# A change to a kernel

A Trainium2 kernel in raw Bass. Each change is traced through the code before it is run; then its result is given, and at the end why.

## The inputs

The reference program's inputs, by name, type and shape:

~~~text
L0_attn_x: float32 [8, 256, 128]
L0_attn_Wq: float32 [128, 128]
L0_attn_bq: float32 [128]
L0_attn_Wk: float32 [128, 128]
L0_attn_bk: float32 [128]
L0_attn_Wv: float32 [128, 128]
L0_attn_bv: float32 [128]
L0_attn_Wo: float32 [128, 128]
L0_attn_bo: float32 [128]
L0_ffn_router_w: float32 [8, 128]
L0_ffn_router_bias: float32 [8]
L0_ffn_sw1: float32 [128, 256]
L0_ffn_sw3: float32 [128, 256]
L0_ffn_sw2: float32 [256, 128]
L0_ffn_ew1: float32 [8, 128, 128]
L0_ffn_ew2: float32 [8, 128, 128]
~~~

## The kernel

This version passes the check below. Parts that the changes do not touch are left out, as marked.

~~~python
from contextlib import ExitStack
import numpy as np
import concourse.bass as bass
from concourse import mybir
F32 = mybir.dt.float32
F32R = mybir.dt.float32r
ALU = mybir.AluOpType
ACT = mybir.ActivationFunctionType
AX = mybir.AxisListType
P = 128
NB, S = 8, 256
H, HD = 16, 8
TOK = NB * S
NTILE = TOK // P
GT = 512
NG = TOK // GT
TPG = GT // P
QT = S // P
NT = 4
HPS = 4
NHALF = NB * NT * QT
NMAX = 3
NE = 8
PIECES = 16
NSH = 2
NSHARED = NG * NSH
SHARED = range(NE, NE + NSHARED)
NUNITS = NG * (NSH + NE)
NHB = 4
VW = HD + 1
ROWS = 32
COPIES = ((1, 0, 0), (0, 0, 1))
NC = 4
WARM = 10
SHIFT_D = (0, 4)
NDIRECT = 2 * NT
SCALE = float(np.float32(1.0) / np.sqrt(np.float32(HD)))
EPS = 1e-5
SPLIT = 512 + NE * P
W1, W3, E1, W2, E2, RW = 0, 256, 512, 512 + NE * P, 512 + NE * P + 256, 512 + 2 * NE * P + 256
WCOLS = RW + NE
class Slot:
    def __init__(self, s=None, m=None):
        self.s, self.m, self.pv, self.jobs = s, m, [], []
def lay_out_slots():
    slots = [Slot() for _ in range(14)]
    for n in range(12):
        slots[n + 2].m = n
    for n, job in ((0, ("first", 0)), (0, ("first", 1)), (0, ("high", 0)), (1, ("first", 2)),
                   (2, ("first", 3)), (2, ("first", 4)), (3, ("first", 5)), (4, ("first", 6)), (5, ("first", 7)), (7, ("k", 1)),
                   (8, ("v", 1)), (8, ("store", (1, 1))), (9, ("q", 1)), (9, ("store", (1, 0))), (10, ("shift", 0)),
                   (10, ("v", 0)), (11, ("k", 2)), (12, ("q", 2)), (12, ("split rw", 0))):
        slots[n].jobs.append(job)
    at, m = {}, 12
    for s in range(NHALF):
        slot = at[s] = Slot(s, m if m < NHALF else None)
        m += 1
        if s >= 2:
            slot.pv.append(s - 2)
        slots.append(slot)
    for s in range(NHALF, NHALF + NUNITS + 12):
        at[s] = Slot()
        slots.append(at[s])
    for p in (NHALF - 2, NHALF - 1):
        at[p + 2].pv.append(p)
    def put(s, *jobs):
        at[s].jobs += jobs
    put(0, ("store", (2, 1)), ("store", (2, 0)), ("load w", 0))
    put(1, ("bo", 0))
    for n in range(NG):
        put(2 + 2 * n, ("add bo", n))
    put(4, ("v", 2))
    for n, job in ((8, ("k", 3)), (9, ("store", (3, 1))), (10, ("q", 3)), (12, ("store", (3, 0))), (13, ("v", 3))):
        put(n, job)
    for n in range(PIECES):
        put(18 + 2 * n, ("split w", n))
    for b in range(1, NB):
        slot = next(n for n in range(len(slots)) if slots[n].m == 8 * b + 7) + 1
        slots[slot].jobs.insert(0, ("shift", b))
    route = (("route0", 1), ("sig", 2), ("route1", 3), ("route2", 4), ("route3", 6), ("rank", 8), ("route4", 9), ("den", 10),
             ("route5", 11))
    for b in range(NB - 1):
        first = 8 * (b + 1)
        for kind, n in (("norm", 2), ("attT", 3), ("wo", 4), ("y", 5), ("yT", 8)):
            put(first + n, (kind, b))
        if b < NB - 2:
            put(first + 9, ("router", b))
        if b % 2:
            for kind, n in route:
                put(first + 9 + n, (kind, b // 2))
            if b // 2 < 2:
                put(first + 22, ("combT", b - 1))
                put(first + 23, ("combT", b))
                put(first + 25, ("load gates", b // 2))
    for u in range(NUNITS):
        put(NHALF + u, ("unit", u))
        put(NHALF + u + 2, ("down", u))
    for n, job in ((2, ("norm", NB - 1)), (4, ("attT", NB - 1)), (5, ("wo", NB - 1)), (5, ("y", NB - 1)), (8, ("router", NB - 2)),
                   (9, ("combT", 4)), (10, ("yT", NB - 1)), (10, ("combT", 5)), (11, ("router", NB - 1)), (12, ("load gates", 2)),
                   (24, ("combT", NB - 2)), (25, ("combT", NB - 1)), (26, ("load gates", 3))):
        put(NHALF + n, job)
    for kind, n in route:
        put(NHALF + 11 + n, (kind, NG - 1))
    for g in range(NG):
        s = NHALF + last_of(g)
        for f, (group, _, _) in enumerate(FIN):
            if group == g:
                put(s + 3, ("accT", f))
                put(s + 4, ("finT", f))
                put(s + 8, ("norm2", f))
    for slot in slots:
        slot.jobs += [("rstd2", n) for kind, n in slot.jobs if kind == "finT"]
    return slots
def group_of(u):
    if u in SHARED:
        return divmod(u - SHARED.start, NSH)
    e = u if u < NE else u - NSHARED
    return e // NE, NSH + e % NE
def first_of(g):
    return min(u for u in range(NUNITS) if group_of(u)[0] == g)
def last_of(g):
    return max(u for u in range(NUNITS) if group_of(u)[0] == g)
FIN = [(g, 0, TPG) for g in range(NG - 1)] + [(NG - 1, t, t + TPG // 2) for t in (0, TPG // 2)]
def build_layer(nc, x, x_t, w_attn, w_first, b_first, b_rows, w_ffn, out):
    ctx = ExitStack()
    with ctx:
        def sb(name, shape, dt=F32):
            return ctx.enter_context(nc.sbuf_tensor(name, shape, dt))
        def sem(name):
            return ctx.enter_context(nc.semaphore(name))
        gate_dram = nc.dram_tensor("gate_scratch", (NG, NE, GT), F32, kind="Internal").ap()
        wa_all = sb("wa", [P, 4 * P + 3])
        wa = wa_all[:, 0:4 * P].rearrange("p (w d) -> p w d", w=4)
        bqkv = wa_all[:, 4 * P:]
        brow = sb("brow", [P, P + NE])
        bo_all = sb("bo_all", [P, P])
        wf = sb("wf", [P, RW])
        rw = sb("rw", [P, NE])
        wf_hi = sb("wf_hi", [P, SPLIT], F32R)
        wf_lo = sb("wf_lo", [P, SPLIT], F32R)
        rw_parts = sb("rw_parts", [P, 2, NE], F32R)
        ident = sb("ident", [P, P])
        earlier = sb("earlier", [P, NE, NE])
        minus_half = sb("minus_half", [P, TPG])
        first_cols = sb("first_cols", [P, 4 * NT + 2])
        b1, b1_low, low_rows = first_cols[:, 0:2 * NT], first_cols[:, 2 * NT:4 * NT], first_cols[:, 4 * NT:]
        xs = sb("xs", [P, NTILE, P])
        yt_hi = sb("yt_hi", [P, TOK], F32R)
        yt_lo = sb("yt_lo", [P, TOK], F32R)
        xt = sb("xt", [P, TOK])
        qstack = sb("qstack", [P, NT, TOK], F32R)
        kstack = sb("kstack", [P, NT, TOK], F32R)
        stacks = (qstack, kstack)
        gates_mem = sb("gates_mem", [P, 2, NE * GT])
        qk = gates_mem[:, 0, 0:2 * GT].rearrange("p (i t) -> p i t", i=2)
        parts = [gates_mem[:, 1, n * 4 * GT:(n + 1) * 4 * GT].rearrange("p (i h t) -> p i h t", i=2, h=2).bitcast(F32R)
                 for n in range(2)]
        v = sb("v", [P, NTILE * H // 2, 3 * VW])
        v_parts = v[:, :, :].rearrange("p n (k w) -> p n k w", k=3)
        top = sb("top", [P, HPS, NT, QT])
        top_parts = sb("top_parts", [P, 2, HPS, 2, NT, QT], F32R)
        top_rows = sb("top_rows", [2 * NT * HPS, 2, S], F32R)
        probs_mem = sb("probs_mem", [P, 2 * HPS * QT * S])
        probs = probs_mem[:, :].rearrange("p (n j q) -> p n j q", n=2, j=HPS)
        w1 = probs_mem[:, 0:2 * NT * P].rearrange("p (t i d) -> p t i d", t=NT, i=2)
        first_high, first_raw = (probs_mem[:, 2 * NT * P + n * 4 * S:2 * NT * P + (n + 1) * 4 * S].rearrange(
            "p (n i t) -> p n i t", n=2, i=2) for n in range(2))
        att_raw = sb("att_raw", [P, 2, 2, S])
        rsum = sb("rsum", [P, QT * H // 2, 2])
        att = sb("att", [P, QT, P])
        att_t = sb("att_t", [P, S])
        res1 = sb("res1", [P, QT, P])
        stats1 = sb("stats1", [P, QT, 6])
        mv1 = sb("mv1", [P, QT, 2])
        rstd1 = sb("rstd1", [P, QT])
        expl = sb("expl", [P, TPG, NE])
        sig = sb("sig", [P, TPG, NE])
        sel = sb("sel", [P, TPG, NE])
        diff = sb("diff", [P, TPG, NE, NE])
        tie = sb("tie", [P, TPG, NE, NE])
        rank = sb("rank", [P, TPG, NE])
        mask = sb("mask", [P, TPG, NE])
        picked = sb("picked", [P, TPG, NE])
        den = sb("den", [P, TPG])
        den_ok = sb("den_ok", [P, TPG])
        den_inv = sb("den_inv", [P, TPG])
        equal_share = sb("equal_share", [P, TPG])
        comb = sb("comb", [P, TPG, NE])
        comb_t = sb("comb_t", [NE, 2, S])
        hid = sb("hid", [P, NHB, GT])
        acc_t = xt[:, 0:GT]
        res2 = xt[:, GT:2 * GT].rearrange("p (t d) -> p t d", t=TPG)
        act_out = xt[:, 2 * GT:].rearrange("p (n t) -> p n t", n=2)
        stats2 = sb("stats2", [P, TPG, 6])
        mv2 = sb("mv2", [P, TPG, 2])
        rstd2 = sb("rstd2", [P, TPG])
        ring = [ctx.enter_context(nc.psum_tensor(f"ring{i}", [P, 512], F32)) for i in range(2)]
        max_bank = [ctx.enter_context(nc.psum_tensor(f"max_bank{i}", [P, 512], F32)) for i in range(NMAX)]
        pv_bank = ctx.enter_context(nc.psum_tensor("pv_bank", [P, 512], F32))
        misc_bank = ctx.enter_context(nc.psum_tensor("misc_bank", [P, 512], F32))
        sum_bank = ctx.enter_context(nc.psum_tensor("sum_bank", [P, 512], F32))
        first_bank = [ring[0], ring[1], pv_bank, sum_bank]
        acc_bank = [sum_bank] + max_bank
        xt_loaded = [sem(f"xt_loaded{n}") for n in range(NG + 1)]
        stack_set = sem("stack_set")
        x_loaded, wa_loaded, brow_loaded, rw_loaded, wf_loaded = (
            sem("x_loaded"), sem("wa_loaded"), sem("brow_loaded"), sem("rw_loaded"), sem("wf_loaded"))
        w1_loaded = [sem(f"w1_loaded{n}") for n in range(3)]
        first_cols_loaded = sem("first_cols_loaded")
        ident_set, earlier_set, v_ones_set = sem("ident_set"), sem("earlier_set"), sem("v_ones_set")
        first_proj, first_read, first_dve, first_pool = sem("first_proj"), sem("first_read"), sem("first_dve"), sem("first_pool")
        qk_hi_made, qk_lo_made = sem("qk_hi_made"), sem("qk_lo_made")
        stack_stored = [[sem(f"stack_stored{u}_{i}") for i in range(2)] for u in range(NG)]
        shift_loaded = [sem(f"shift_loaded{i}") for i in range(2)]
        max_scores, max_taken, top_split = sem("max_scores"), sem("max_taken"), sem("top_split")
        scores_made, probs_made, pv_made, pv_taken = sem("scores_made"), sem("probs_made"), sem("pv_made"), sem("pv_taken")
        misc_made, misc_act, misc_dve = sem("misc_made"), sem("misc_act"), sem("misc_dve")
        dve_chain, pool_chain = sem("dve_chain"), sem("pool_chain")
        xb_made, stats_made, y_made, yt_hi_made = sem("xb_made"), sem("stats_made"), sem("y_made"), sem("yt_hi_made")
        route_dve, route_pool = sem("route_dve"), sem("route_pool")
        gate_stored = [sem(f"gate_stored{i}") for i in range(2)]
        gates_loaded = [sem(f"gates_loaded{i}") for i in range(2)]
        rw_split, w_hi_made, w_split = sem("rw_split"), sem("w_hi_made"), sem("w_split")
        up_made, act_made, sh_read, hid_dve, down_made = (
            sem("up_made"), sem("act_made"), sem("sh_read"), sem("hid_dve"), sem("down_made"))
        acc_taken, fin_stats, fin_rstd, fin_out = sem("acc_taken"), sem("fin_stats"), sem("fin_rstd"), sem("fin_out")
        out_stored = sem("out_stored")
        slots = lay_out_slots()
        tail = next(n for n, slot in enumerate(slots) if ("unit", 0) in slot.jobs)
        TAKER = {"k": "act", "q": "act", "v": "act", "bo": "dve", "shift": "act", "norm": "dve", "attT": "act", "wo": "dve",
                 "yT": "dve", "router": "act", "combT": "act", "third": "hid", "finT": "dve"}
        def taker(u):
            return TAKER[u[0]]
        uses, bank_of, before = [], {}, {}
        latest, rotation = {}, 0
        early_bank = {("v", 1): (ring[1], 6), ("v", 0): (pv_bank, 7)}
        for n, slot in enumerate(slots):
            banks = ([misc_bank, sum_bank] if n < tail else [misc_bank, max_bank[2]] if n < tail + 3
                     else [misc_bank, pv_bank, max_bank[2]] if n < tail + 14 else [misc_bank, pv_bank])
            for kind, u in slot.jobs:
                use = ("third", u) if kind == "unit" and u in SHARED else (kind, u)
                if use[0] not in TAKER:
                    continue
                uses.append(use)
                if use in early_bank:
                    bank_of[use] = early_bank[use][0]
                    continue
                bank = banks[rotation % len(banks)]
                rotation += 1
                before[use], bank_of[use], latest[bank.name] = latest.get(bank.name), bank, use
        made = {u: sum(w[0] != "third" for w in uses[:i + 1]) for i, u in enumerate(uses)}
        taken = {u: sum(taker(w) == taker(u) for w in uses[:i + 1]) for i, u in enumerate(uses)}
        staged = [u for u in uses if u[0] in ("q", "k")]
        ring_uses = []
        for slot in slots:
            if slot.s is not None:
                ring_uses += [("scores", 2 * slot.s), ("scores", 2 * slot.s + 1)]
            ring_uses += [job for job in slot.jobs if job[0] == "unit"]
        ring_at = {use: n for n, use in enumerate(ring_uses)}
        def s_heads(s):
            return (0, 1) if s % 2 == 0 else (2, 3)
        def m_heads(m):
            return (2, 3) if m % 2 == 0 else (0, 1)
        def ring_of(use):
            return ring[ring_at[use] % 2]
        def misc_of(u):
            return bank_of[u]
        def wait_hid(eng, u):
            eng.wait_ge(hid_dve, u + 1)
        def wait_taken(eng, u):
            if taker(u) == "hid":
                wait_hid(eng, u[1])
            else:
                eng.wait_ge({"act": misc_act, "dve": misc_dve}[taker(u)], taken[u])
        def wait_bank(eng, u):
            if u in early_bank:
                eng.wait_ge(first_read, early_bank[u][1])
            elif before[u] is not None:
                wait_taken(eng, before[u])
            elif bank_of[u] in max_bank:
                eng.wait_ge(max_taken, 2 * NHALF)
            elif bank_of[u] is pv_bank:
                eng.wait_ge(pv_taken, 2 * NB)
            elif bank_of[u] is sum_bank:
                eng.wait_ge(first_read, NDIRECT)
        def wait_stored(eng, u):
            for i in range(2):
                eng.wait_ge(stack_stored[u][i], 16 * len(COPIES[i]) * NT)
        def wait_first(eng, n):
            eng.wait_ge(*((first_dve, 1) if n == 0 else (first_pool, n)))
        def copy_rows(eng, u, i):
            k = staged.index(("qk"[i], u))
            eng.wait_ge(stack_set, 2)
            for c in sorted(range(len(COPIES[i])), key=lambda c: COPIES[i][c]):
                part = COPIES[i][c]
                eng.wait_ge(qk_lo_made if part else qk_hi_made, k + 1)
                for t in range(NT):
                    eng.dma_start(stacks[i][c:P:NC, t, tokens(u)].bitcast(F32),
                                  parts[u % 2][ROWS * t:ROWS * (t + 1), i, part, :].bitcast(F32)).then_inc(
                                      stack_stored[u][i], 16)
        def link(eng, chain, count, ins):
            count[0] += 1
            ins.then_inc(chain, 1)
            eng.wait_ge(chain, count[0])
        def tokens(g):
            return slice(g * GT, (g + 1) * GT)
        def tiles(g):
            return slice(g * TPG, (g + 1) * TPG)
        block = ctx.enter_context(nc.Block())
        @block.sync
        def _(sp):
# ... lines 312 to 314 left out
            for n, cols in enumerate(x_cols):
                if n == 2:
                    sp.wait_ge(first_proj, 3)
                sp.dma_start(xt[:, cols], x_t[:, cols]).then_inc(xt_loaded[n], 16)
                if n == 0:
                    sp.dma_start(first_cols[:, :], b_first).then_inc(first_cols_loaded, 16)
# ... lines 321 to 324 left out
            for slot in slots:
                for kind, n in slot.jobs:
                    if kind == "load w":
                        sp.dma_start(wf[:, :], w_ffn[:, 0:RW]).then_inc(wf_loaded, 16)
                    if kind == "load gates":
# ... lines 330 to 339 left out
                        sp.dma_start(gates_mem[:, n % 2, :], src.to_broadcast([P, NE * GT])).then_inc(gates_loaded[n % 2], 16)
                    if kind == "store" and n != (1, 0):
                        copy_rows(sp, *n)
                    if kind == "combT":
# ... lines 344 to 353 left out
        def _(pool):
            cnt = [0]
            def chain(ins):
                link(pool, pool_chain, cnt, ins)
# ... lines 358 to 369 left out
            for slot in slots:
                for kind, n in slot.jobs:
# ... lines 372 to 383 left out
                    if kind == "first" and n:
# ... lines 385 to 389 left out
                        ins.then_inc(first_pool, 1)
                    if kind == "store" and n == (1, 0):
                        copy_rows(pool, *n)
                    if kind in ("q", "k"):
# ... lines 394 to 398 left out
                        pool.tensor_tensor(part[:, i, 1, :], qk[:, i, :], part[:, i, 0, :].bitcast(F32),
                                           ALU.subtract).then_inc(qk_lo_made, 1)
                    if kind == "add bo":
                        if n == 0:
                            wait_taken(pool, ("bo", 0))
                            pool.wait_ge(x_loaded, 16 * NG)
                        pool.tensor_tensor(xs[:, tiles(n), :], xs[:, tiles(n), :],
                                           bo_all[:, None, :].to_broadcast([P, TPG, P]), ALU.add).then_inc(xb_made, 1)
                    if kind == "y":
                        pool.wait_ge(stats_made, n + 1)
                        chain(pool.tensor_scalar(rstd1[:, :], mv1[:, :, 1], EPS, None, ALU.add))
                        chain(pool.tensor_tensor(rstd1[:, :], rstd1[:, :], minus_half[:, 0:QT], ALU.pow))
                        for t in range(QT):
# ... lines 412 to 414 left out
                    if kind == "rstd2":
                        pool.wait_ge(fin_stats, n + 1)
                        t = slice(*FIN[n][1:])
                        chain(pool.tensor_scalar(rstd2[:, t], mv2[:, t, 1], EPS, None, ALU.add))
                        pool.tensor_tensor(rstd2[:, t], rstd2[:, t], minus_half[:, t], ALU.pow).then_inc(fin_rstd, 1)
                    if kind == "route0":
                        wait_taken(pool, ("router", 2 * n + 1))
                        pool.tensor_scalar(expl[:, :, :], expl[:, :, :], 1.0, None, ALU.add).then_inc(route_pool, 1)
                    if kind == "route1":
                        pool.wait_ge(route_dve, 3 * n + 1)
                        chain(pool.tensor_tensor(sel[:, :, :], sig[:, :, :],
                                                 brow[:, None, P:].to_broadcast([P, TPG, NE]), ALU.add))
                        for t in range(TPG):
                            ins = pool.tensor_tensor(diff[:, t, :, :], sel[:, t, None, :].to_broadcast([P, NE, NE]),
# ... lines 429 to 435 left out
                    if kind == "route3":
# ... lines 437 to 439 left out
                        pool.tensor_tensor(diff[:, :, :, :], diff[:, :, :, :], tie[:, :, :, :],
                                           ALU.add).then_inc(route_pool, 1)
                    if kind == "route4":
                        pool.wait_ge(route_dve, 3 * n + 2)
                        chain(pool.tensor_scalar(mask[:, :, :], rank[:, :, :], 1.5, None, ALU.is_lt))
                        pool.tensor_tensor(picked[:, :, :], mask[:, :, :], sig[:, :, :], ALU.mult).then_inc(route_pool, 1)
                    if kind == "route5":
                        pool.wait_ge(route_dve, 3 * n + 3)
                        chain(pool.tensor_scalar(den_ok[:, :], den[:, :], 1e-9, None, ALU.is_gt))
                        chain(pool.tensor_scalar(equal_share[:, :], den_ok[:, :], -0.5, 0.5, ALU.mult, ALU.add))
                        chain(pool.tensor_tensor(den_inv[:, :], den_inv[:, :], den_ok[:, :], ALU.mult))
                        chain(pool.tensor_tensor(picked[:, :, :], picked[:, :, :],
# ... lines 452 to 454 left out
                        if n:
                            pool.wait_ge(misc_made, made["combT", 2 * n - 1])
                        pool.tensor_tensor(comb[:, :, :], picked[:, :, :], mask[:, :, :], ALU.add).then_inc(route_pool, 1)
        @block.scalar
        def _(act):
# ... lines 460 to 561 left out
        def _(dve):
            cnt = [0]
            def chain(ins):
                link(dve, dve_chain, cnt, ins)
            dve.memset(kstack[:, :, GT:].bitcast(F32), 1.0).then_inc(stack_set, 1)
            for slot in slots:
# ... lines 568 to 572 left out
                    for r in range(2):
                        dve.wait_ge(max_scores, 2 * m + r + 1)
                        dve.tensor_reduce(top[:, m_heads(m)[r], t, :],
                                          max_bank[(2 * m + r) % NMAX][:, :].rearrange("p (h k) -> p h k", h=2),
                                          AX.X, ALU.max).then_inc(max_taken, 1)
                    if m % 8 == 7:
                        dve.wait_ge(max_taken, 2 * m + 2)
                        if b >= 2:
                            dve.wait_ge(misc_made, made["shift", b - 2])
                        tops = top[:, :, :, :].rearrange("p j t q -> p j (t q)")
                        hi, lo = (top_parts[:, b % 2, :, n, :, :].rearrange("p j t q -> p j (t q)") for n in range(2))
                        chain(dve.tensor_scalar(hi, tops, -1.0, None, ALU.mult))
                        dve.scalar_tensor_tensor(out=lo, in0=tops, scalar=-1.0, in1=hi.bitcast(F32), op0=ALU.mult,
                                                 op1=ALU.subtract).then_inc(top_split, 1)
                for kind, b in slot.jobs:
                    if kind in TAKER:
                        misc = misc_of((kind, b))
                    if kind == "high":
                        dve.wait_ge(first_read, b + 1)
                        for i in range(2):
                            ins = dve.scalar_tensor_tensor(out=stacks[i][:, b, 0:S], in0=first_bank[b][:, i * S:(i + 1) * S],
                                                           scalar=b1[:, i * NT + b:i * NT + b + 1], in1=first_high[:, b % 2, i, :],
                                                           op0=ALU.add, op1=ALU.subtract)
                        ins.then_inc(first_dve, 1)
                    if kind == "bo":
                        dve.wait_ge(brow_loaded, 16)
                        dve.wait_ge(misc_made, made[kind, b])
                        dve.tensor_tensor(bo_all[:, :], misc[:, 0:P], brow[:, 0:P], ALU.add).then_inc(misc_dve, 1)
                    if kind == "norm":
                        dve.wait_ge(misc_made, made[kind, b])
                        heads = misc[:, :].rearrange("p (n r) -> p n r", r=32)[:, :, 0:2 * VW].rearrange(
                            "p n (k w) -> p n k w", k=2)
                        chain(dve.reciprocal(rsum[:, :, :], heads[:, :, :, HD]))
                        dve.tensor_tensor(att[:, :, :].rearrange("p t (n k d) -> p (t n) k d", k=2, d=HD), heads[:, :, :, 0:HD],
                                          rsum[:, :, :, None].to_broadcast([P, QT * H // 2, 2, HD]),
                                          ALU.mult).then_inc(misc_dve, 1)
                    if kind == "wo":
                        dve.wait_ge(misc_made, made[kind, b])
                        dve.wait_ge(xb_made, b // 2 + 1)
                        if b:
                            dve.wait_ge(y_made, b)
                        dve.tensor_tensor(res1[:, :, :], misc[:, 0:S].rearrange("p (t d) -> p t d", t=QT),
                                          xs[:, QT * b:QT * b + QT, :], ALU.add).then_inc(misc_dve, 1)
                        wait_taken(dve, (kind, b))
                        for t in range(QT):
                            ins = dve.bn_stats(stats1[:, t, :], res1[:, t, :])
                        chain(ins)
                        for t in range(QT):
                            ins = dve.bn_aggr(mv1[:, t, :], stats1[:, t, :])
                        ins.then_inc(stats_made, 1)
                    if kind == "yT":
                        dve.wait_ge(yt_hi_made, b + 1)
                        dve.tensor_tensor(yt_lo[:, b * S:(b + 1) * S], misc[:, 0:S],
                                          yt_hi[:, b * S:(b + 1) * S].bitcast(F32), ALU.subtract).then_inc(misc_dve, 1)
                    if kind == "sig":
                        dve.wait_ge(route_pool, 4 * b + 1)
                        dve.reciprocal(sig[:, :, :], expl[:, :, :]).then_inc(route_dve, 1)
                    if kind == "rank":
                        dve.wait_ge(route_pool, 4 * b + 2)
                        dve.tensor_reduce(rank[:, :, :], diff[:, :, :, :], AX.X, ALU.add).then_inc(route_dve, 1)
                    if kind == "den":
                        dve.wait_ge(route_pool, 4 * b + 3)
                        chain(dve.tensor_reduce(den[:, :], picked[:, :, :], AX.X, ALU.add))
                        chain(dve.tensor_scalar(den_inv[:, :], den[:, :], 1e-9, None, ALU.add))
                        dve.reciprocal(den_inv[:, :], den_inv[:, :]).then_inc(route_dve, 1)
                    if kind == "unit":
                        g, n = group_of(b)
                        dve.wait_ge(act_made, b + 1)
                        if b >= NHB:
                            dve.wait_ge(down_made, b - NHB + 1)
                        if n < NSH:
                            dve.scalar_tensor_tensor(out=act_out[:, b % 2, :], in0=act_out[:, b % 2, :], scalar=1.0,
                                                     in1=ring_of((kind, b))[:, :], op0=ALU.add, op1=ALU.mult).then_inc(sh_read, 1)
                            dve.wait_ge(sh_read, b - SHARED.start + 1)
                            dve.scalar_tensor_tensor(out=hid[:, b % NHB, :], in0=act_out[:, b % 2, :], scalar=0.5,
                                                     in1=misc_of(("third", b))[:, :], op0=ALU.mult, op1=ALU.mult).then_inc(hid_dve, 1)
                        else:
                            dve.wait_ge(gates_loaded[g % 2], 16 * (g // 2 + 1))
                            e = n - NSH
                            dve.tensor_tensor(hid[:, b % NHB, :], act_out[:, b % 2, :], gates_mem[:, g % 2, e * GT:(e + 1) * GT],
                                              ALU.mult).then_inc(hid_dve, 1)
                    if kind == "finT":
                        g, t0, t1 = FIN[b]
                        dve.wait_ge(misc_made, made[kind, b])
                        if g and t0 == 0:
                            dve.wait_ge(fin_out, g)
                        dve.tensor_tensor(res2[:, t0:t1, :], misc[:, t0 * P:t1 * P].rearrange("p (t d) -> p t d", d=P),
                                          xs[:, g * TPG + t0:g * TPG + t1, :], ALU.add).then_inc(misc_dve, 1)
                        wait_taken(dve, (kind, b))
                        for t in range(t0, t1):
                            ins = dve.bn_stats(stats2[:, t, :], res2[:, t, :])
                        chain(ins)
                        for t in range(t0, t1):
                            ins = dve.bn_aggr(mv2[:, t, :], stats2[:, t, :])
                        ins.then_inc(fin_stats, 1)
                    if kind == "norm2":
                        g, t0, t1 = FIN[b]
                        dve.wait_ge(fin_rstd, b + 1)
                        for t in range(t0, t1):
                            ins = dve.tensor_scalar(xs[:, g * TPG + t, :], res2[:, t, :], mv2[:, t, 0:1],
                                                    rstd2[:, t:t + 1], ALU.subtract, ALU.mult)
                        ins.then_inc(fin_out, 1)
        @block.tensor
        def _(pe):
            mm = nc.tensor.matmul
            def three(out_ap, w_hi, w_lo, m_hi, m_lo, first, last):
                mm(out_ap, w_lo, m_hi, start=first, stop=False)
                mm(out_ap, w_hi, m_lo, start=False, stop=False)
                return mm(out_ap, w_hi, m_hi, start=False, stop=last)
            def wait_ring(use):
                if ring_at[use] < 2:
                    return
                kind, n = ring_uses[ring_at[use] - 2]
                if kind == "scores":
                    pe.wait_ge(probs_made, n + 1)
                elif n in SHARED:
                    pe.wait_ge(sh_read, n - SHARED.start + 1)
                else:
                    pe.wait_ge(act_made, n + 1)
            def scores(s, r, kt):
                (b, t), j = divmod(s // 2, NT), s_heads(s)[r]
                rows, k = slice(ROWS * j, ROWS * (j + 1)), b * S + kt * P
                ins = mm(ring_of(("scores", 2 * s + r))[:, kt * S:(kt + 1) * S], kstack[rows, t, k:k + P],
                         qstack[rows, t, b * S:(b + 1) * S], start=True, stop=True)
                if kt == QT - 1:
                    ins.then_inc(scores_made, 1)
            def maxima(m, r, qt):
                (b, t), j = divmod(m // 2, NT), m_heads(m)[r]
                rows, q = slice(ROWS * j, ROWS * (j + 1)), b * S + qt * P
                ins = mm(max_bank[(2 * m + r) % NMAX][:, qt * S:(qt + 1) * S], qstack[rows, t, q:q + P],
                         kstack[rows, t, b * S:(b + 1) * S], start=True, stop=True)
                if qt == QT - 1:
                    ins.then_inc(max_scores, 1)
            def times_v(p):
                (b, t), kt = divmod(p // 2, NT), p % 2
                n, k = divmod(t, 2)
                if p == 0:
                    pe.wait_ge(v_ones_set, 2)
                if t == 0 and kt == 0 and b % 2 == 0:
                    wait_taken(pe, ("v", b // 2))
                if p % 4 == 0 and p:
                    pe.wait_ge(pv_taken, p // 4)
                pe.wait_ge(probs_made, 4 * (p // 2 + 1))
                for j in range(HPS):
                    ins = mm(pv_bank[32 * j:32 * j + 2 * VW, 0:S],
                             v[:, (QT * b + kt) * H // 2 + HPS * n + j, k * VW:(k + 2) * VW],
                             probs[:, p // 2 % 2, j, kt * S:(kt + 1) * S], start=p % 4 == 0, stop=p % 4 == 3)
                ins.then_inc(pv_made, 1)
            pe.wait_ge(ident_set, 1)
            for _ in range(WARM):
                mm(pv_bank[:, 0:P], ident[:, :], ident[:, :], start=True, stop=True)
            for slot in slots:
                s, m = slot.s, slot.m
                if s is not None and s % 8 == 0:
                    pe.wait_ge(shift_loaded[s // 8 % 2], 16 * (s // 16 + 1))
                    if s == 0:
                        pe.wait_ge(first_read, NDIRECT)
                        wait_taken(pe, ("v", 1))
                if m is not None:
                    if m < 2 * NDIRECT and m % 2 == 0:
                        wait_first(pe, m // 2)
                    if m % 16 == 0 and m:
                        wait_stored(pe, m // 16)
                    if m == 16:
                        pe.wait_ge(stack_set, 2)
                for r in range(2):
                    if s is not None:
                        wait_ring(("scores", 2 * s + r))
                    if m is not None and 2 * m + r >= NMAX:
                        pe.wait_ge(max_taken, 2 * m + r - NMAX + 1)
                    for t in range(QT):
                        if s is not None:
                            scores(s, r, t)
                        if m is not None:
                            maxima(m, r, t)
                for p in slot.pv:
                    times_v(p)
                for kind, b in slot.jobs:
                    if kind in TAKER:
                        misc = misc_of((kind, b))
                        wait_bank(pe, (kind, b))
                    if kind == "first":
                        batch, t = divmod(b, NT)
                        if t == 0:
                            pe.wait_ge(xt_loaded[batch], 16)
                        if b < 3:
                            pe.wait_ge(w1_loaded[b], 16)
                        if b >= 4:
                            wait_first(pe, b - 4)
                        for i in range(2):
                            ins = mm(first_bank[b % 4][:, i * S:(i + 1) * S], w1[:, t, i, :], xt[:, batch * S:(batch + 1) * S],
                                     start=True, stop=True)
                        ins.then_inc(first_proj, 1)
                    if kind in ("q", "k"):
                        if (kind, b) == staged[0]:
                            pe.wait_ge(wa_loaded, 16)
                        if kind == "k":
                            pe.wait_ge(xt_loaded[b + 1], 16)
                        mm(misc[:, :], wa[:, "qk".index(kind), :], xt[:, tokens(b)], start=True, stop=True).then_inc(misc_made, 1)
                    if kind == "v":
                        for t in range(TPG):
                            ins = mm(misc[:, t * P:(t + 1) * P], xt[:, (b * TPG + t) * P:(b * TPG + t + 1) * P], wa[:, 2, :],
                                     start=True, stop=True)
                        ins.then_inc(misc_made, 1)
                    if kind == "bo":
                        mm(misc[:, 0:P], bqkv[:, 2:3].to_broadcast([P, P]), wa[:, 3, :], start=True, stop=True).then_inc(misc_made, 1)
                    if kind == "shift":
                        pe.wait_ge(top_split, b + 1)
                        for t in range(QT):
                            ins = nc.tensor.transpose(
                                misc[0:2 * NT * HPS, t * P:(t + 1) * P],
                                top_parts[:, b % 2, :, :, :, t].rearrange("p j n t -> p (j n t)").bitcast(F32), ident[:, :])
                        ins.then_inc(misc_made, 1)
                    if kind == "norm":
                        pe.wait_ge(pv_taken, 2 * (b + 1))
                        for t in range(QT):
                            for n in range(2):
                                ins = nc.tensor.transpose(misc[:, (2 * t + n) * P:(2 * t + n + 1) * P],
                                                          att_raw[:, b % 2, n, t * P:(t + 1) * P], ident[:, :])
                        ins.then_inc(misc_made, 1)
                    if kind == "attT":
                        wait_taken(pe, ("norm", b))
                        for t in range(QT):
                            ins = nc.tensor.transpose(misc[:, t * P:(t + 1) * P], att[:, t, :], ident[:, :])
                        ins.then_inc(misc_made, 1)
                    if kind == "wo":
                        wait_taken(pe, ("attT", b))
                        for t in range(QT):
                            ins = mm(misc[:, t * P:(t + 1) * P], att_t[:, t * P:(t + 1) * P], wa[:, 3, :],
                                     start=True, stop=True)
                        ins.then_inc(misc_made, 1)
                    if kind == "yT":
                        pe.wait_ge(y_made, b + 1)
                        for t in range(QT):
                            ins = nc.tensor.transpose(misc[:, t * P:(t + 1) * P], xs[:, QT * b + t, :], ident[:, :])
                        ins.then_inc(misc_made, 1)
                    if kind == "router":
                        pe.wait_ge(rw_split, 1)
                        wait_taken(pe, ("yT", b))
                        for t in range(QT):
                            tok = slice((QT * b + t) * P, (QT * b + t + 1) * P)
                            ins = three(misc[:, t * NE:(t + 1) * NE], yt_hi[:, tok], yt_lo[:, tok],
                                        rw_parts[:, 0, :], rw_parts[:, 1, :], True, True)
                        ins.then_inc(misc_made, 1)
                    if kind == "combT":
                        pe.wait_ge(route_pool, 4 * (b // 2) + 4)
                        for t in range(QT):
                            ins = nc.tensor.transpose(misc[0:NE, t * P:(t + 1) * P], comb[:, QT * (b % 2) + t, :], ident[:, :])
                        ins.then_inc(misc_made, 1)
                    if kind == "unit":
                        g, n = group_of(b)
                        if b == 0:
                            pe.wait_ge(w_split, PIECES)
                        wait_taken(pe, ("yT", 2 * g + 1))
                        wait_ring((kind, b))
                        bank = ring_of((kind, b))
                        if n < NSH:
                            c = slice(W1 + n * P, W1 + (n + 1) * P)
                            three(bank[:, :], wf_hi[:, c], wf_lo[:, c], yt_hi[:, tokens(g)], yt_lo[:, tokens(g)], True, True)
                            wait_bank(pe, ("third", b))
                            c = slice(W3 + n * P, W3 + (n + 1) * P)
                            three(misc_of(("third", b))[:, :], wf_hi[:, c], wf_lo[:, c], yt_hi[:, tokens(g)],
                                  yt_lo[:, tokens(g)], True, True).then_inc(up_made, 1)
                        else:
                            c = slice(E1 + (n - NSH) * P, E1 + (n - NSH + 1) * P)
                            three(bank[:, :], wf_hi[:, c], wf_lo[:, c], yt_hi[:, tokens(g)], yt_lo[:, tokens(g)],
                                  True, True).then_inc(up_made, 1)
                    if kind == "down":
                        g, n = group_of(b)
                        if b == first_of(g):
                            if acc_bank[g].name in latest:
                                wait_taken(pe, latest[acc_bank[g].name])
                            if g:
                                pe.wait_ge(max_taken, 2 * NHALF)
                        wait_hid(pe, b)
                        c = W2 + n * P
                        mm(acc_bank[g][:, :], wf[:, c:c + P], hid[:, b % NHB, :], start=b == first_of(g),
                           stop=b == last_of(g)).then_inc(down_made, 1)
                    if kind == "finT":
                        g, t0, t1 = FIN[b]
                        pe.wait_ge(acc_taken, b + 1)
                        for t in range(t0, t1):
                            ins = nc.tensor.transpose(misc[:, t * P:(t + 1) * P], acc_t[:, t * P:(t + 1) * P], ident[:, :])
                        ins.then_inc(misc_made, 1)
_ARGS = ("x", "x_t", "w_attn", "w_first", "b_first", "b_rows", "w_ffn")
def lay_out(i):
    def by_tile_group_d(w):
        return w.reshape(-1, 2, HPS, 2, HD).transpose(0, 1, 3, 2, 4).reshape(w.shape)
    def stacked(w):
        rows = np.zeros((len(w), NT, HPS, HD, NC), w.dtype)
        rows[..., 0:NC - 1] = by_tile_group_d(w).reshape(len(w), NT, HPS, HD, 1)
        return rows.reshape(len(w), NT, P)
    xs = np.asarray(i["L0_attn_x"])
    wq, wk = (by_tile_group_d(np.asarray(i[f"L0_attn_W{n}"])) for n in "qk")
    biases = [by_tile_group_d(np.asarray(i[f"L0_attn_b{n}"])[None]).T for n in "qk"] + [np.asarray(i["L0_attn_bv"])[:, None]]
    w_attn = np.concatenate([wq, wk, np.asarray(i["L0_attn_Wv"]), np.asarray(i["L0_attn_Wo"])] + biases, axis=1)
    w_first = np.stack([stacked(np.asarray(i[f"L0_attn_W{n}"])) for n in "qk"], axis=2).reshape(P, -1)
    b_first = [stacked(np.asarray(i[f"L0_attn_b{n}"])[None])[0].T for n in "qk"]
    b_first[1][NC - 1::NC, :] = 1
    low = [np.arange(P)[:, None] % NC == c.index(1) for c in COPIES]
    b_first = np.concatenate(b_first + [np.where(rows, b, 0) for rows, b in zip(low, b_first)] + low, axis=1).astype(xs.dtype)
    b_rows = np.concatenate([np.asarray(i["L0_attn_bo"]), np.asarray(i["L0_ffn_router_bias"])])[None]
    rows = lambda w: np.asarray(w).transpose(1, 0, 2).reshape(P, -1)
    w_ffn = np.concatenate([np.asarray(i["L0_ffn_sw1"]), np.asarray(i["L0_ffn_sw3"]), rows(i["L0_ffn_ew1"]),
                            rows(np.asarray(i["L0_ffn_sw2"]).reshape(NSH, P, P)), rows(i["L0_ffn_ew2"]),
                            np.asarray(i["L0_ffn_router_w"]).T], axis=1)
    return dict(zip(_ARGS, (xs, xs.reshape(TOK, P).T, w_attn, w_first, b_first, b_rows, w_ffn)))
def kernel(**inputs):
    import concourse.bacc as _bacc
    from concourse.bass_utils import run_bass_kernel_spmd as _run
    nc = _bacc.Bacc("TRN2", target_bir_lowering=False, num_devices=1)
    arrays = {f"{n}_dram": np.ascontiguousarray(a) for n, a in lay_out(inputs).items()}
    args = [nc.dram_tensor(n, a.shape, mybir.dt.from_np(a.dtype), kind="ExternalInput").ap() for n, a in arrays.items()]
    args.append(nc.dram_tensor("out_dram", (NB, S, P), F32, kind="ExternalOutput").ap())
    build_layer(nc, *args)
    return _run(nc, [arrays], core_ids=[0]).results[0]["out_dram"]
~~~

## The check

Each version is built for the chip and then run in the instruction-level simulator with its race detector on. The run must end, and the outputs must be finite and agree with the reference within bounds. A version can fail by a data race, a semaphore race, a deadlock, NaN or inf, wrong values, a read of memory that it has not written, or a refusal by the build. The simulator fills memory that was never written with NaN and refuses most reads of bytes that still belong to an earlier tile.

## Change 1, to the kernel above

~~~diff
--- before.py
+++ after.py
@@ -66,11 +66,10 @@
     def put(s, *jobs):
         at[s].jobs += jobs
     put(0, ("store", (2, 1)), ("store", (2, 0)), ("load w", 0))
-    put(1, ("bo", 0))
+    put(3, ("bo", 0))
     for n in range(NG):
-        put(2 + 2 * n, ("add bo", n))
-    put(4, ("v", 2))
-    for n, job in ((8, ("k", 3)), (9, ("store", (3, 1))), (10, ("q", 3)), (12, ("store", (3, 0))), (13, ("v", 3))):
+        put(4 + 2 * n, ("add bo", n))
+    for n, job in ((0, ("v", 2)), (1, ("v", 3)), (8, ("k", 3)), (9, ("store", (3, 1))), (13, ("q", 3)), (14, ("store", (3, 0)))):
         put(n, job)
     for n in range(PIECES):
         put(18 + 2 * n, ("split w", n))
@@ -770,6 +769,7 @@
                             pe.wait_ge(xt_loaded[b + 1], 16)
                         mm(misc[:, :], wa[:, "qk".index(kind), :], xt[:, tokens(b)], start=True, stop=True).then_inc(misc_made, 1)
                     if kind == "v":
+                        pe.wait_ge(xt_loaded[b + 1], 16)
                         for t in range(TPG):
                             ins = mm(misc[:, t * P:(t + 1) * P], xt[:, (b * TPG + t) * P:(b * TPG + t + 1) * P], wa[:, 2, :],
                                      start=True, stop=True)
~~~

### Trace

1. The diff, hunk by hunk.
   - Job `("bo", 0)` moves from `at[1]` to `at[3]`: a rotated PSUM bank, `bo_all`, `misc_dve`.
   - `("add bo", n)` moves from 2+2n to 4+2n: `xs`, `xb_made`.
   - `("v", 2)` moves from 4 to 0 and `("v", 3)` from 13 to 1: `xt`, `wa`, a rotated bank, `v`, `misc_act`.
   - `("q", 3)` moves from 10 to 13 and `("store", (3, 0))` from 12 to 14: `qk`, `parts[1]`, `stack_stored[3][0]`.
   - PE gains `pe.wait_ge(xt_loaded[b + 1], 16)` in every "v" job.

2. Is `xt` present for the earlier v jobs? v 3 reads tokens 1536 to 2047 and now precedes k 3 at `at[8]`, whose wait formerly covered it. The new wait is on `xt_loaded[4]`, the same semaphore that `kind == "k"` uses for those tokens. `xt_loaded` has NG + 1 = 5 entries, so index 4 exists. v 2 waits on `xt_loaded[3]`, which k 2 in slot 11 has already passed. Each semaphore carries one DMA of 16, so the full count means landed data, as the Trainium skill on DMA states.

3. Can the new wait hang? SP issues all x loads before its slot loop, holding only at n == 2 for `first_proj` 3. Jobs first 0 and 1 are in slot 0 and first 2 is in slot 1, while v 1 is in slot 8 and v 0 in slot 10. No v job stands before the third increment. v 0 waits on `xt_loaded[1]` and v 1 on `xt_loaded[2]`, both issued, so there is no cycle.

4. Does the bank rotation still protect each bank? k 1, q 1, shift 0, k 2 and q 2 rotate as misc, sum, misc, sum, misc; v 1 and v 0 use `early_bank`. Then v 2 takes sum, v 3 takes misc, and bo takes sum. v 2's predecessor is k 2, v 3's is q 2 and bo's is v 2. `before`, `made` and `taken` are all recomputed from the same slot list, so `wait_bank` waits for each one's taker. q 1 still meets the `first_read` wait for `sum_bank`. At the tail `latest` is rebuilt too.

5. Do the counts stay in engine order? v 2 and v 3 are taken by act, and bo by dve. Each printed consumer walks `slot.jobs` in order, matching `uses`. The act body is left out, and its counters cannot be checked line by line. The staged order stays k 1, q 1, k 2, q 2, k 3, q 3, hence `staged.index(("q", 3))` remains 5 and `qk_lo_made` 6.

6. Is `bo_all` ready at its reader? Pool in `at[4]` does `wait_taken(pool, ("bo", 0))`, and DVE increments `misc_dve` on the writing add in `at[3]`. Later add-bo jobs follow on Pool. The bo matmul reads `wa` after the `wa_loaded` wait of k 1, earlier on PE.

7. Does `xs` get its bias in time? Additions are now at 4, 6, 8 and 10. wo 0 is at 12 and waits for `xb_made` 1; wo 6 at 60 waits for 4. Pool's y 0 is at 13, after all four additions. Slot 12's DVE work depends only on slot 4's Pool work, which waits only for bo in slot 3. Neither a stale read nor a cycle follows.

8. Does the late q 3 reach its reader? k 3 is at 8 and its store at 9; q 3 is at 13 and its store at 14 on SP. `wait_stored(pe, 3)` applies at m = 48, which is s = 36, long after 14. SP needs only q 3's products from slot 13. `scores` for b = 6 begins at s = 48. For group 3, `copy_rows` still waits for both parts' semaphores.

9. Is the staging memory still free? `load gates` 0 is at 16 + 25 = 41 and overlays `qk`; `load gates` 1 is at 57 and overlays `parts`. Both follow slot 14. PE must also pass `wait_stored(pe, 3)` at s = 36 before the combT jobs of 38 and 39, so the last store has landed before those gates exist.

10. Is `v` written safely, and is `xt` reused safely? v 2 and v 3 write their own token tiles, first read by `times_v` at b = 4 and b = 6 behind `wait_taken(pe, ("v", b // 2))`. The `act_out` overlay on `xt` is used from unit 0 at s = 64. Its `up_made` comes from PE after q 3, and the Trainium skill states matmuls complete in program order.

11. Weighing: the riskiest new access is v 3 reading `xt` before k 3, and the added `xt_loaded[4]` wait closes it. The other moves are carried by recomputed counts. The remaining doubt is the unprinted act body. The forecast is a pass.

Verdict before the run: it passes the check (chance of passing: 90 in 100).

### Result

The version passed the check.

## Why change 1 passed

A near version failed with a data race:

~~~text
RaceCondition: Single-core race (core 0)
READ(xt) without proper synchronization with prior op WRITE(xt) that updates xt_loaded4 to 16, but this READ only waited on xt_loaded4 >= 0. The prior op is SDMA packets on HWDGE queue of SP (qSPDynamicHW) engines 0,1,2,3,4,5,6,7,8,9,10,11,12,13,14,15 (#6 on engine 0).
Prior Instruction I-59 :  SP DMACopy out=[dt.float32@xt_set+1536:[[2048, 128], [1, 512]]] in=[dt.float32@x_t_dram_set+1536:[[2048, 128], [1, 512]]] queue=qSPDynamicHW mode=Copy oob_is_err=True cce_op=AluOpType.bypass single_packet=False ant_dge_precooked=True  update:S[xt_loaded4]+=16
[cut]
~~~

From that version to this one:

~~~diff
--- before.py
+++ after.py
@@ -770,4 +770,5 @@
                         mm(misc[:, :], wa[:, "qk".index(kind), :], xt[:, tokens(b)], start=True, stop=True).then_inc(misc_made, 1)
                     if kind == "v":
+                        pe.wait_ge(xt_loaded[b + 1], 16)
                         for t in range(TPG):
                             ins = mm(misc[:, t * P:(t + 1) * P], xt[:, (b * TPG + t) * P:(b * TPG + t + 1) * P], wa[:, 2, :],
~~~

The version holds because the new line `pe.wait_ge(xt_loaded[b + 1], 16)` stands before the v matmuls. The schedule edit puts `("v", 3)` at 1, while `("k", 3)` stays at 8. Formerly v 3 stood at 13, behind the k job's own `pe.wait_ge(xt_loaded[b + 1], 16)`, which also covered its read of `xt`. Moved ahead of k 3, v 3 loses that cover. v 2 does not, since k 2 in slot 11 already waited on `xt_loaded[3]`. v 1 follows k 1, and v 0 follows the waits of first 0 and first 4.

The near version differs only by lacking this line. Its message names I-59, the SP DMACopy into `xt` at offset 1536, 512 wide: tokens 1536 to 2047, the group of v 3. It says the READ "only waited on xt_loaded4 >= 0". The reading instruction is cut, but it is likely a v 3 matmul.

The deciding rule is that a read needs proper synchronization with the load's completion, here a wait; the message shows it. The Trainium skill on DMA adds that only the full 16 means all data landed. On a chip the unguarded read could take stale `xt` (not run).

The new wait cannot block its own load: SP's printed hold is `first_proj` 3, met by first 2 in slot 1, before any v job.

The trace in hindsight. The forecast was right. Step 2 decided it: v 3 now precedes k 3 and the added wait on `xt_loaded[4]` replaces the lost cover. The near run confirms that this access was the risk.

Step 7 is false in "depends only on slot 4's Pool work, which waits only for bo in slot 3". wo 0 on DVE also waits on `misc_made`, and the first add bo also has `pool.wait_ge(x_loaded, 16 * NG)`, that is 64.

The bank order, the slots and the store and gate times recount correctly. Step 5 said openly that the act body is unprinted; step 3's "all x loads" also leans on the left-out `x_cols`, and step 10 on the unprinted writer of `act_out`. The pass settles these doubts for the simulator only.

To carry over. When a matmul job is moved ahead of another job on the same engine, check whether that other job's DMA wait was the only one covering the moved read, and if so, that the moved read is covered again, as here by the moved job's own wait for the full count.
